# Last-image tail: filler matmuls on the tensor engine, the low-part split of the final tiles moved from VectorE to GpSimd, and a new schedule for the final output tiles

A Trainium2 kernel in raw Bass, reviewed for correctness before it was run.

## The reference

~~~python
import numpy as np
import jax
import jax.numpy as jnp
def _softmax(x, axis=-1):
    return jax.nn.softmax(x, axis=axis)
def _gelu(x):
    return jax.nn.gelu(x, approximate=True)
def _silu(x):
    return jax.nn.silu(x)
def _sigmoid(x):
    return jax.nn.sigmoid(x)
def _layernorm(x, axis=-1, eps=1e-5):
    m = jnp.mean(x, axis=axis, keepdims=True)
    v = jnp.var(x, axis=axis, keepdims=True)
    return (x - m) / jnp.sqrt(v + eps)
def _scatter_add(tgt, idx, src, axis=0):
    return tgt.at[idx].add(src)
def _segment_sum(src, seg, n):
    return jax.ops.segment_sum(src, seg, n)
kernel_name = 'mk_conv_seq_d1_conv_nhwc512_0f6552'
def setup_inputs(seed: int = 0):
    np.random.seed(seed)
    _w = jnp.asarray
    def _rec_inputs():
        import jax
        import jax.numpy as jnp
        _gk = jax.random.key(seed)
        x = -0.0001748 + 1 * jax.random.normal(jax.random.fold_in(_gk, 1), (16, 30, 30, 512), jnp.float32)
        return x
    x = _rec_inputs()
    def _L0_conv_setup():
        import jax, jax.numpy as jnp
        import numpy as np
        D_MODEL = 512
        NUM_HEADS = 8
        BIAS_SIZE = 2 * 30 - 1
        LN_EPS = 1e-05
        def _spatial_bias_matrix(spatial_bias, H, W):
            idx = jnp.arange(H * W)
            hh, ww = (idx // W, idx % W)
            dist = jnp.abs(hh[:, None] - hh[None, :]) + jnp.abs(ww[:, None] - ww[None, :])
            return spatial_bias[:, 0][dist]
        key = jax.random.key(seed)
        ks = jax.random.split(key, 12)
        d = D_MODEL
        s = 1.0 / np.sqrt(d)
        inp = {'x': jax.random.normal(ks[0], (16, 30, 30, d), dtype=jnp.float32), 'wq': jax.random.normal(ks[1], (d, d), dtype=jnp.float32) * s, 'bq': jnp.zeros((d,), jnp.float32), 'wk': jax.random.normal(ks[2], (d, d), dtype=jnp.float32) * s, 'bk': jnp.zeros((d,), jnp.float32), 'wv': jax.random.normal(ks[3], (d, d), dtype=jnp.float32) * s, 'bv': jnp.zeros((d,), jnp.float32), 'wo': jax.random.normal(ks[4], (d, d), dtype=jnp.float32) * s, 'bo': jnp.zeros((d,), jnp.float32), 'ln_gamma': jnp.ones((d,), jnp.float32), 'ln_beta': jnp.zeros((d,), jnp.float32), 'spatial_bias': jax.random.normal(ks[5], (BIAS_SIZE, BIAS_SIZE), dtype=jnp.float32) * 0.02}
        return inp
    _L0_conv_all = _L0_conv_setup()
    _L0_conv_in = {k: v for k, v in _L0_conv_all.items() if k in ('wq', 'bq', 'wk', 'bk', 'wv', 'bv', 'wo', 'bo', 'ln_gamma', 'ln_beta', 'spatial_bias', )}
    del _L0_conv_all
    return {
        "x": x,
        "L0_conv_wq": _L0_conv_in["wq"],
        "L0_conv_bq": _L0_conv_in["bq"],
        "L0_conv_wk": _L0_conv_in["wk"],
        "L0_conv_bk": _L0_conv_in["bk"],
        "L0_conv_wv": _L0_conv_in["wv"],
        "L0_conv_bv": _L0_conv_in["bv"],
        "L0_conv_wo": _L0_conv_in["wo"],
        "L0_conv_bo": _L0_conv_in["bo"],
        "L0_conv_ln_gamma": _L0_conv_in["ln_gamma"],
        "L0_conv_ln_beta": _L0_conv_in["ln_beta"],
        "L0_conv_spatial_bias": _L0_conv_in["spatial_bias"],
    }
def reference(x, L0_conv_wq, L0_conv_bq, L0_conv_wk, L0_conv_bk, L0_conv_wv, L0_conv_bv, L0_conv_wo, L0_conv_bo, L0_conv_ln_gamma, L0_conv_ln_beta, L0_conv_spatial_bias):
    import jax
    import jax.numpy as jnp
    def _L0_conv_ref(x, wq, bq, wk, bk, wv, bv, wo, bo, ln_gamma, ln_beta, spatial_bias):
        import jax, jax.numpy as jnp
        import numpy as np
        D_MODEL = 512
        NUM_HEADS = 8
        BIAS_SIZE = 2 * 30 - 1
        LN_EPS = 1e-05
        def _spatial_bias_matrix(spatial_bias, H, W):
            idx = jnp.arange(H * W)
            hh, ww = (idx // W, idx % W)
            dist = jnp.abs(hh[:, None] - hh[None, :]) + jnp.abs(ww[:, None] - ww[None, :])
            return spatial_bias[:, 0][dist]
        B, H, W, d_model = x.shape
        S = H * W
        d_k = d_model // NUM_HEADS
        x_seq = x.reshape(B, S, d_model)
        def proj(w, b):
            return (x_seq @ w + b).reshape(B, S, NUM_HEADS, d_k).transpose(0, 2, 1, 3)
        q = proj(wq, bq)
        k = proj(wk, bk)
        v = proj(wv, bv)
        scores = jnp.einsum('bhqd,bhkd->bhqk', q, k) / jnp.sqrt(jnp.float32(d_k))
        scores = scores + _spatial_bias_matrix(spatial_bias, H, W)[None, None]
        attn = jax.nn.softmax(scores, axis=-1)
        ctx = jnp.einsum('bhqk,bhkd->bhqd', attn, v)
        ctx = ctx.transpose(0, 2, 1, 3).reshape(B, S, d_model)
        out = ctx @ wo + bo
        resid = out + x_seq
        mu = jnp.mean(resid, axis=-1, keepdims=True)
        var = jnp.mean((resid - mu) ** 2, axis=-1, keepdims=True)
        out = (resid - mu) * jax.lax.rsqrt(var + LN_EPS) * ln_gamma + ln_beta
        return out.reshape(B, H, W, d_model)
    def _gn(v, G=32, eps=1e-5):
        B_, H_, W_, C_ = v.shape
        g = v.reshape(B_, H_, W_, G, C_ // G)
        m = jnp.mean(g, axis=(1, 2, 4), keepdims=True)
        s = jnp.var(g, axis=(1, 2, 4), keepdims=True)
        return ((g - m) / jnp.sqrt(s + eps)).reshape(v.shape)
    def _ln_c(v, eps=1e-6):
        m = jnp.mean(v, axis=-1, keepdims=True)
        s = jnp.var(v, axis=-1, keepdims=True)
        return (v - m) / jnp.sqrt(s + eps)
    def _ln_t(v, eps=1e-5):
        m = jnp.mean(v, axis=-1, keepdims=True)
        s = jnp.var(v, axis=-1, keepdims=True)
        return (v - m) / jnp.sqrt(s + eps)
    def _to_tokens(v):
        B_, H_, W_, C_ = v.shape
        return v.reshape(B_, H_ * W_, C_)
    def _from_tokens(t, like):
        return t.reshape(like.shape)
    x = _L0_conv_ref(x, L0_conv_wq, L0_conv_bq, L0_conv_wk, L0_conv_bk, L0_conv_wv, L0_conv_bv, L0_conv_wo, L0_conv_bo, L0_conv_ln_gamma, L0_conv_ln_beta, L0_conv_spatial_bias)
    return x
_drawn_inputs = setup_inputs
def setup_inputs(seed=0):
    import zlib
    import numpy as np
    out = dict(_drawn_inputs(seed))
    spreads = {'L0_conv_bq': (0.0, 0.8),
     'L0_conv_bk': (0.0, 2.0),
     'L0_conv_bv': (0.0, 0.1),
     'L0_conv_bo': (0.0, 0.1),
     'L0_conv_ln_gamma': (1.0, 0.2),
     'L0_conv_ln_beta': (0.0, 0.1)}
    factors = {'L0_conv_spatial_bias': 39.002}
    for name, (base, spread) in spreads.items():
        noise = np.random.default_rng([zlib.crc32(name.encode()), seed]).standard_normal(out[name].shape)
        drawn = base * np.exp(spread * noise) if base else spread * noise
        out[name] = jnp.asarray(drawn.astype(out[name].dtype))
    for name, factor in factors.items():
        out[name] = (out[name] * factor).astype(out[name].dtype)
    return out
~~~

## The kernel before

This version passed the check below.

Parts that the change does not touch are left out, as marked.

~~~python
from contextlib import ExitStack
import concourse.bass as bass
from concourse import mybir
F32 = mybir.dt.float32
F32R = mybir.dt.float32r
ALU = mybir.AluOpType
ACT = mybir.ActivationFunctionType
B, GRID, D, HEADS = 16, 30, 512, 8
S = GRID * GRID
DK = D // HEADS
TT = 128
FULL = S // TT
REST = S - FULL * TT
REST_ROWS = REST * B
NT = FULL + 1
HALF = S // 2
QUAD = 32
BLOCKS = -(-HALF // QUAD)
SK = BLOCKS * QUAD
KT = D // 128
PAIRS = HEADS // 2
PER_PAIR = GRID // 2
UNITS = PAIRS * PER_PAIR
PER_GROUP = 5
PAIR_GROUPS = -(-PER_PAIR // PER_GROUP)
GROUPS = PAIRS * PAIR_GROUPS
BIAS = 2 * GRID - 1
WIN = HALF // GRID + 2 * (PER_PAIR - 1)
EPS = 1e-5
BIG = 3.0e38
CLAMP = 80.0
PARTS = 3
TERMS = [(0, 0), (0, 1), (1, 0)]
KEY, QUERY = 0, 1
NEEDS = {0: (0, 1, 2), HALF // (2 * GRID): (3,)}
PIECES = [(KEY, 0), (KEY, 1), (QUERY, 0), (QUERY, 1)]
AHEAD = 6
RING = 7
STATS = 4
SLOTS = 4
END = UNITS + 10
PV_UNITS = [6, 10, 16, 20, 26, 30, 36, 40, 46, 50, 56, 60]
SPLIT_UNITS = [-3, -1, 3, 5, 9, 13, 15]
REST_UNIT = 3
LOAD_X = [19, 21, 25, 28, 31, 33, 35, 37]
X_UNITS = [26, 28, 30, 33, 35, 37, 39, 41]
STAGE_SLOT = [0, 1, 2, 3, 0, 1, 0]
STAGES = 4
LOADS = {5: (1, 0), 7: (1, 1), 9: (1, 2), 11: (1, 3), 21: (2, 0), 23: (2, 1), 25: (2, 2), 27: (2, 3),
         35: (3, 0), 37: (3, 1), 39: (3, 2), 41: (3, 3), 56: (4, 0), 57: (4, 1), 58: (4, 2), 59: (4, 3)}
FINAL_UNITS = [54, 54, 58, 58, 62, 62, 64, 64]
FINAL_EVICT = [57, 57, 61, 61, 64, 65, 66, 67]
def pv_groups(u):
    return [g for g, at in enumerate(PV_UNITS) if at == u]
def pieces(p, js=range(4)):
    return [("piece", p, j) for j in js]
def value(t):
    return ("value", t)
def out(t):
    return ("out", t)
GAPS = {2: [out(0)] + pieces(1, (2,)), 4: [out(1)] + pieces(1, (3,)), 8: [out(2)] + pieces(2, (0,)), 12: [out(3)] + pieces(2, (1,)),
        14: [out(4)] + pieces(2, (2,)), 18: [out(5)] + pieces(2, (3,)), 22: [out(6)] + pieces(3, (0,)), 24: pieces(3, (2, 1)),
        28: pieces(3, (3,)), 32: [value(0), value(1)], 34: [value(2)], 38: [value(3), value(4)], 42: [value(5), value(6)],
        44: pieces(4, (0,)), 48: pieces(4, (1, 2)), 52: pieces(4, (3,)), 54: pieces(5, (0,)), 58: pieces(5, (1,))}
SEQUENCE = [item for u in sorted(GAPS) for item in GAPS[u]]
EVICT = {item: u + (2 if n and item[0] != "out" else 1) for u in GAPS for n, item in enumerate(GAPS[u])}
XB = 128
X_BLOCKS = XB // QUAD
X_TILES = -(-S // XB)
BANK = {item: n % 2 for n, item in enumerate(SEQUENCE)}
EARLY = [j for j in range(4) if ("piece", PAIRS + 1, j) in SEQUENCE]
PROLOGUE = [("first_xt", t) for t in range(NT)] + pieces(4) + [value(t) for t in range(NT)] + pieces(5, EARLY) + [("bv_wo", 0)]
PROLOGUE_STEPS = {-6: [value(0), value(1), value(2)], -4: [value(3), value(4), value(5)],
                  -2: [value(6), value(7)] + pieces(5, EARLY) + [("bv_wo", 0)]}
def bank_of(item):
    if item[0] in ("first_xt", "final"):
        return item[1] % 2
    if item[0] == "bv_wo":
# ... lines 79 to 104 left out
BANKS = 2
COUNTS = [[len(in_bank(PROLOGUE, bank)), len(in_bank(order(True, False), bank)),
# ... lines 107 to 154 left out
def known(n, least=0):
    return isinstance(n, int) and n <= least
def rows(t):
    return REST_ROWS if t == FULL else TT
def group_of_tile(t):
# ... lines 160 to 177 left out
def attention_layernorm(nc, x, wq, bq, wk, bk, wv, bv, wo, bo, gamma, beta, spatial_bias, out):
    x_t = x.rearrange("b h w d -> b (h w) d")
    out_t = out.rearrange("b h w d -> b (h w) d")
    with ExitStack() as ctx:
        def sb(name, shape, dt=F32):
            return ctx.enter_context(nc.sbuf_tensor(name, shape, dt))
        def sem(name):
            return ctx.enter_context(nc.semaphore(name))
        def dram(name, shape, dt):
            return nc.dram_tensor(name, shape, dt, kind="Internal").ap()
# ... lines 188 to 195 left out
        with nc.sbuf_tensor("last_tokens", [TT, NT, D], F32) as last_tokens:
# ... lines 197 to 205 left out
        with nc.sbuf_tensor("x_turned", [128, 2, D], F32) as x_turned:
# ... lines 207 to 248 left out
        s_ps = ctx.enter_context(nc.psum_tensor("s_ps", [128, 2, 2, 512], F32))
        pv_ps = ctx.enter_context(nc.psum_tensor("pv_ps", [128, 2, 512], F32))
        r_ps = ctx.enter_context(nc.psum_tensor("r_ps", [128, BANKS, 512], F32))
# ... lines 252 to 323 left out
        def first_x(t):
# ... lines 325 to 327 left out
            return turned_flat[0:TT, at:at + D]
        def y_of(t, final):
            return last_tokens[0:rows(t), t, :] if final else y[0:rows(t), t % SLOTS, :]
        def staged(im, t):
            n = rows(t)
            return turned_flat[0:n, t * D:t * D + D] if im is pro else (
                stage[0:n, STAGE_SLOT[t], :] if STAGE_SLOT[t] < 2 else stage_too[0:n, STAGE_SLOT[t] - 2, :])
        def context_of(t):
            if t == FULL:
                return ctx_rest[:, :, :, :].rearrange("p a i b -> p a (i b)")
# ... lines 338 to 342 left out
        def out_no(im, work):
            return FULL * (im.b if work[0] == "final" else im.b - 1) + work[1]
        def columns(half):
            return slice(half * HALF, (half + 1) * HALF)
        @block.sync
        def _(sp):
# ... lines 349 to 371 left out
            for b in range(2):
                for r in range(2):
                    sp.dma_start(v_dram[b, r, HALF:SK, :], stage[0:SK - HALF, 0, :]).then_inc(v_padded, 16)
            def keep_split(kind, first, rest, src, kept):
                sp.wait_ge(lo_done[first], 1)
                for part in range(2):
                    sp.dma_start(w_split[0, :, kind, part, :, :], w_sb[:, kind, part, :, :].bitcast(F32)).then_inc(kept, 16)
                sp.wait_ge(lo_done[rest], 1)
                for p in range(1, PAIRS):
                    for part in range(2):
                        sp.dma_start(w_split[p, :, kind, part, :, :],
                                     src[:, part, :, 128 * p - 128:128 * p].bitcast(F32)).then_inc(kept, 16)
            keep_split(KEY, "wk0", "wk", wk_split, wk_kept)
            sp.dma_start(raw_wo, by_rows(wo)).then_inc(wo_raw, 16)
# ... lines 386 to 396 left out
            def rest_values(b):
                sp.wait_ge(v_rest_kept, 16)
                sp.dma_start(v_dram[b % 2, 1, HALF - REST:HALF, :], v_rest[:, b, :]).then_inc(v_rest_in, 16)
            def load_x(b, t, a):
                n = x_rows(t)
# ... lines 402 to 409 left out
            def store(im, work):
# ... lines 411 to 417 left out
                else:
                    sp.dma_start(out_t[b, t * TT:t * TT + TT, :], y_of(t, final)).then_inc(stored[t % SLOTS], 16)
            def body(im, u):
                for work in im.evicted(u):
# ... lines 422 to 471 left out
        def _(pe):
            def bank_wait(im, use):
                bank, n = bank_of(use), im.use(use)
                if not known(n):
                    pe.wait_ge(bank_free[bank], n)
            def first_xt(t):
                use = ("first_xt", t)
                bank, tile, n = bank_of(use), first_x(t), rows(t)
                bank_wait(pro, use)
                pe.wait_ge(first_x_in[t], 16 * REST if t == FULL else 16)
                for k in range(KT):
                    last = pe.transpose(r_ps[:, bank, k * TT:k * TT + n], tile[0:n, 128 * k:128 * k + 128], ident[0:n, 0:n])
                last.then_inc(bank_full[bank], 1)
            def first_xt_ready(t):
                use = ("first_xt", t)
                pe.wait_ge(bank_free[bank_of(use)], pro.use(use) + 1)
            def piece(im, p, j):
                kind, half = PIECES[j]
                use = ("piece", p, j)
                bank, pair = bank_of(use), im.pair(p)
                bank_wait(im, use)
                if im is pro and j == 0:
                    first_xt_ready(NT - 2)
                    first_xt_ready(NT - 1)
                if p == PAIRS and im is not pro:
                    pe.wait_ge(x_lo, X_TILES * im.b + x_tiles_to(HALF * (half + 1)))
                if half == 0:
                    if known(pair):
                        pe.wait_ge(lo_done[("wk0", "wq0")[kind]], 1)
                    else:
                        pe.wait_ge(w_in[kind], 16 * pair)
                for k in range(KT):
                    for i, (a, c) in enumerate(TERMS):
# ... lines 505 to 507 left out
            def value_tile(im, t):
                bank = bank_of(("value", t))
                n, at = rows(t), TT * t
                bank_wait(im, ("value", t))
                if im is not pro:
                    pe.wait_ge(x_lo, X_TILES * im.b + x_tiles_to(at + TT))
                elif t == 0:
                    pe.wait_ge(lo_done["wv"], 1)
                for k in range(KT):
                    for i, (a, c) in enumerate(TERMS):
                        last = pe.matmul(r_ps[0:n, bank, :], rest_xt[:, a, k, :] if t == FULL else xt[:, a, k, at:at + n], wv_sb[:, c, k, :],
                                         start=(k == 0 and i == 0), stop=(k == KT - 1 and i == PARTS - 1))
                last.then_inc(bank_full[bank], 1)
            def bv_through_wo(im):
                use = ("bv_wo", 0)
                bank = bank_of(use)
                bank_wait(im, use)
                pe.wait_ge(bv_widened, KT)
                pe.wait_ge(wo_raw, 16)
                for k in range(KT):
                    last = pe.matmul(r_ps[0:TT, bank, :], bv_wide[:, k, :], raw_wo[:, k, :], start=(k == 0), stop=(k == KT - 1))
                last.then_inc(bank_full[bank], 1)
            def out_tile(im, work):
                t = work[1]
                bank = bank_of(work)
                bank_wait(im, work)
                if work[0] == "final":
                    pe.wait_ge(final_lo, t + 1)
                else:
                    pe.wait_ge(split_lo, out_no(im, work) + 1)
                for k in range(KT):
                    for i, (a, c) in enumerate(TERMS):
                        last = pe.matmul(r_ps[0:rows(t), bank, :], ctx_split[:, t % 2, a, k, 0:rows(t)], wo_sb[:, c, k, :],
                                         start=(k == 0 and i == 0), stop=(k == PAIRS - 1 and i == PARTS - 1))
                last.then_inc(bank_full[bank], 1)
            def work_on(im, work):
                if work[0] == "first_xt":
                    first_xt(work[1])
                elif work[0] == "piece":
                    piece(im, work[1], work[2])
                elif work[0] == "value":
                    value_tile(im, work[1])
                elif work[0] == "bv_wo":
                    bv_through_wo(im)
                else:
                    out_tile(im, work)
            def scores(im, u):
                p, v = divmod(u, PER_PAIR)
                unit = im.unit(u)
                if v in NEEDS:
                    of = im if p else pro if im.first else Image(im.b - 1, first=im.b == 1)
                    for bank in range(BANKS):
                        mine = pieces(p or PAIRS, [j for j in NEEDS[v] if p != 1 or j not in EARLY])
                        mine = [of.use(use) + 1 for use in mine if bank_of(use) == bank]
                        if mine:
                            pe.wait_ge(bank_free[bank], max(mine))
                        elif p == 1 and v == 0:
                            pe.wait_ge(bank_free[bank], im.start(bank))
                if not known(unit, 1):
                    pe.wait_ge(scores_min, 2 * (unit - 1))
                for a in range(2):
                    q0 = GRID * (2 * v + a)
                    for r in range(2):
                        row = 2 * QUAD * a + QUAD * r
                        for head in range(2):
                            d = slice(DK * head, DK * head + DK)
                            last = pe.matmul(s_ps[row:row + QUAD, u % 2, head, 0:HALF], q_sb[d, p % 2, q0:q0 + QUAD],
                                             k_sb[d, p % 2, columns(r)], start=True, stop=True, skip_group_check=True)
                last.then_inc(scores_full, 1)
            def context(im, g):
                p, gi = divmod(g, PAIR_GROUPS)
                n, group = group_units(g), im.group(g)
                pe.wait_ge(turned, im.unit(PER_PAIR * p + PER_GROUP * gi + n))
                if gi == 0:
                    pe.wait_ge(v_in[p % 2], 64 * (PAIRS // 2 * im.b + p // 2 + 1))
                if not known(group):
                    pe.wait_ge(ctx_kept, group)
                for j in range(BLOCKS):
                    for a in range(2):
                        half = slice(2 * QUAD * a, 2 * QUAD * a + 2 * QUAD)
                        for head in range(2):
                            d = slice(DK * head, DK * head + DK)
                            last = pe.matmul(pv_ps[d, a, 0:n * GRID].rearrange("d (u w) -> d u w", u=n),
                                             values[half, p % 2, j, d],
                                             prob_t[half, g % 2, 0:n, head, QUAD * j:QUAD * j + GRID],
                                             start=(j == 0), stop=(j == BLOCKS - 1), skip_group_check=True)
                last.then_inc(pv_full, 1)
            pe.wait_ge(ident_ok, 1)
            for t in range(NT):
                work_on(pro, ("first_xt", t))
            for work in pieces(4):
                work_on(pro, work)
            pe.wait_ge(q_cleared, 1)
            def body(im, u):
                if u % 2 == 0:
                    for x in (u + AHEAD, u + AHEAD + 1):
                        if im.live(x):
                            scores(im, x)
                if u < 0:
                    for work in PROLOGUE_STEPS.get(u, []):
                        work_on(pro, work)
                    return
                for of, g in im.groups(u):
                    context(of, g)
                for work in im.background(u):
                    work_on(im, work)
            images(pe, body)
        @block.scalar
        def _(act):
            def weight_hi(name, dst, src, scale=1.0):
                nc.scalar.activation(dst, src, ACT.Copy, scale=scale).then_inc(hi_done[name], 1)
            def by_rows(w):
                return w.rearrange("(t p) n -> p t n", p=128)
            def next_weights(kind, p):
                act.dma_start(w_sb[:, kind, :, :, :].bitcast(F32), w_split[(p + 1) % PAIRS, :, kind]
                              ).then_inc(w_in[kind], 16)
            def first_hi_of(t):
                m, bank = rows(t), bank_of(("first_xt", t))
                act.wait_ge(bank_full[bank], pro.use(("first_xt", t)) + 1)
                turned_x = r_ps[:, bank, 0:KT * TT].rearrange("p (k t) -> p k t", k=KT)[:, :, 0:m]
                if t == FULL:
                    nc.scalar.activation(xt[:, 0, :, FULL * TT:S], turned_x[:, :, 0:m:B], ACT.Copy)
                    nc.scalar.activation(rest_xt[:, 0, :, :], turned_x, ACT.Copy).then_inc(first_hi, 1)
                else:
                    nc.scalar.activation(xt[:, 0, :, t * TT:t * TT + m], turned_x, ACT.Copy).then_inc(first_hi, 1)
            def keep_piece(im, p, j):
                kind, half = PIECES[j]
# ... lines 635 to 639 left out
                dst, bias = (q_sb, bq_col) if kind == QUERY else (k_sb, bk_col)
                nc.scalar.activation(dst[:, p % 2, columns(half)], r_ps[:, bank, 0:HALF], ACT.Identity,
                                     bias=bias[:, p % PAIRS:p % PAIRS + 1]).then_inc(bank_free[bank], 1)
                if half and not (im is pro and p == PAIRS) and not (im.last and p == PAIRS - 1):
                    next_weights(kind, p)
            def stage_value(im, t):
                use = ("value", t)
                bank = bank_of(use)
                n = rows(t)
                if im is pro and t == 0:
                    act.wait_ge(lo_done["wq"], 1)
# ... lines 651 to 659 left out
                act.wait_ge(bank_full[bank], im.use(use) + 1)
                nc.scalar.activation(staged(im, t), r_ps[0:n, bank, :], ACT.Copy).then_inc(bank_free[bank], 1)
                act.wait_ge(bank_free[bank], im.use(use) + 1)
                act.nop(nofuse=True).then_inc(v_staged, 1)
# ... lines 664 to 697 left out
            def keep_context(im, g):
# ... lines 699 to 708 left out
                nc.scalar.activation(
                    ctx_sb[:, p, q0:q0 + n * 2 * GRID].rearrange("d (u a w) -> d u a w", u=n, a=2),
                    pv_ps[:, :, 0:n * GRID].rearrange("d a (u w) -> d u a w", u=n), ACT.Copy).then_inc(ctx_kept, 1)
            def final_split(im, t):
                m = rows(t)
                if t == FULL:
# ... lines 715 to 718 left out
                act.wait_ge(bank_full[bank_of(use)], im.use(use) + 1)
                nc.scalar.activation(ctx_split[:, t % 2, 0, :, 0:m], context_of(t), ACT.Copy).then_inc(final_hi, 1)
            q_scale = -float(DK) ** -0.5
            act.dma_start(raw_wq[:, :, 0:128], by_rows(wq)[:, :, 0:128]).then_inc(wq0_raw, 16)
# ... lines 723 to 790 left out
        def _(dve):
            pitch = grid.ap[0][0]
            centre = (GRID + 1) * BIAS + GRID - 1
            def quadrant(n):
# ... lines 795 to 797 left out
                dve.wait_ge(grid_made, n + 1)
                nc.vector.tensor_scalar(to, by_distance, -1.0, None, ALU.mult).then_inc(grid_made, 1)
            def weight_lo(name, dst, hi, src, scale=1.0):
                dve.wait_ge(hi_done[name], 1)
                nc.vector.scalar_tensor_tensor(out=dst, in0=src, scalar=scale, in1=hi.bitcast(F32), op0=ALU.mult,
                                               op1=ALU.subtract).then_inc(lo_done[name], 1)
            def first_lo_of(t):
                use = ("first_xt", t)
# ... lines 806 to 817 left out
            def turn_x(im, t):
# ... lines 819 to 823 left out
                if n >= 2:
                    dve.wait_ge(x_lo, n - 1)
                nc.vector.transpose(out=x_turned[:, t % 2, 0:width], in_=x_nat[:, x_slot(t), 0:width]).then_inc(x_turn, 1)
            def biased_scores(im, u):
                unit, v = im.unit(u), u % PER_PAIR
# ... lines 829 to 838 left out
            def turn(im, u):
# ... lines 840 to 847 left out
                if v % PER_GROUP == 0 and not known(group, 1):
                    dve.wait_ge(pv_full, group - 1)
                nc.vector.transpose(out=prob_t[:, g % 2, v % PER_GROUP, :, :].rearrange("p h k -> p (h k)"),
                                    in_=prob[:, im.unit(u) % RING, :, :].rearrange("p h k -> p (h k)")).then_inc(turned, 1)
            def out_sum(im, work):
                t, final = work[1], work[0] == "final"
                y = y_of(t, final)
                i, m, n = t % SLOTS, rows(t), out_no(im, work) + 1
                bank, use = bank_of(work), im.use(work)
                dve.wait_ge(bank_full[bank], use + 1)
                if final:
                    dve.wait_ge(final_bias, t + 1)
                else:
                    dve.wait_ge(res_bias, n)
                nc.vector.tensor_tensor(y, r_ps[0:m, bank, :], y, ALU.add).then_inc(bank_free[bank], 1)
                dve.wait_ge(bank_free[bank], use + 1)
                nc.vector.bn_stats(stats[0:m, i, :], y).then_inc(stats_done, 1)
                dve.wait_ge(stats_done, n)
                nc.vector.bn_aggr(mean_var[0:m, i, :], stats[0:m, i, :]).then_inc(mean_done, 1)
                dve.wait_ge(mean_done, n)
                nc.vector.scalar_tensor_tensor(out=y, in0=y, scalar=mean_var[0:m, i, 0:1], in1=gamma_all[0:m, :],
                                               op0=ALU.subtract, op1=ALU.mult).then_inc(centred, 1)
            def out_norm(im, work):
                t, n = work[1], out_no(im, work) + 1
                i, m, y = t % SLOTS, rows(t), y_of(t, work[0] == "final")
                dve.wait_ge(centred, n)
                dve.wait_ge(rstd_done, n)
                nc.vector.scalar_tensor_tensor(out=y, in0=y, scalar=rstd[0:m, i:i + 1], in1=beta_all[0:m, :],
                                               op0=ALU.mult, op1=ALU.add).then_inc(shifted, 1)
            def final_split(im, t):
                m, src = rows(t), context_of(t)
                dve.wait_ge(final_hi, t + 1)
                nc.vector.tensor_tensor(ctx_split[:, t % 2, 1, :, 0:m], src, ctx_split[:, t % 2, 0, :, 0:m].bitcast(F32),
                                        ALU.subtract).then_inc(final_lo, 1)
            q_scale = -float(DK) ** -0.5
            dve.wait_ge(line_in, 16)
            nc.vector.memset(grid[:, 0:2 * BIAS], 0.0).then_inc(grid_made, 1)
            weight_lo("wk0", w_sb[:, KEY, 1, :, :], w_sb[:, KEY, 0, :, :], raw_wk[:, :, 0:128])
            for t in range(NT):
                first_lo_of(t)
                if t == 1:
                    weight_lo("wq0", w_sb[:, QUERY, 1, :, :], w_sb[:, QUERY, 0, :, :], raw_wq[:, :, 0:128], q_scale)
                if t % 2:
                    quadrant(t // 2)
            dve.wait_ge(columns_in, 48)
            nc.vector.tensor_scalar(bq_col[:, :], bq_col[:, :], q_scale, None, ALU.mult).then_inc(bq_scaled, 1)
            weight_lo("wv", wv_sb[:, 1, :, :], wv_sb[:, 0, :, :], raw_wv)
            weight_lo("wk", wk_split[:, 1], wk_split[:, 0], raw_wk[:, :, 128:D])
            weight_lo("wq", wq_split[:, 1], wq_split[:, 0], raw_wq[:, :, 128:D], q_scale)
            dve.wait_ge(ident_ok, 1)
            for k in range(KT):
                nc.vector.tensor_scalar(bv_wide[:, k, :], ident[:, 0:TT], 0.0, bv_col[:, k:k + 1], ALU.mult, ALU.add
                                        ).then_inc(bv_widened, 1)
            dve.wait_ge(lo_done["wv"], 1)
            dve.wait_ge(window_made, 1)
            nc.vector.memset(prob[:, :, :, HALF:SK], 0.0).then_inc(prob_cleared, 1)
            dve.wait_ge(prob_cleared, 1)
            def body(im, u):
# ... lines 906 to 912 left out
                if u < 0:
                    if u == -3:
                        weight_lo("wo", wo_sb[:, 1, :, :], wo_sb[:, 0, :, :], raw_wo)
                    if u == -1:
                        dve.wait_ge(small_in, 16 * 3)
                        use = ("bv_wo", 0)
                        bank = bank_of(use)
                        dve.wait_ge(bank_full[bank], pro.use(use) + 1)
                        nc.vector.tensor_tensor(bo_all[:, :], r_ps[0:TT, bank, :], bo_all[:, :], ALU.add
                                                ).then_inc(bank_free[bank], 1)
                        dve.wait_ge(bank_free[bank], pro.use(use) + 1)
                        dve.wait_ge(lo_done["wo"], 1)
                    return
                for work in im.evicted(u):
                    if work[0] in ("out", "final"):
                        out_sum(im, work)
                for work in im.out_tiles(u - 2) + im.finals(u - 1):
                    out_norm(im, work)
                for t in range(NT):
                    if im.last and FINAL_UNITS[t] - 1 == u:
                        final_split(im, t)
            images(dve, body)
        @block.gpsimd
        def _(pool):
            nc.gpsimd.memset(ident[:, :], 0.0).then_inc(ident_zero, 1)
            nc.gpsimd.memset(minus_half, -0.5).then_inc(ident_zero, 1)
            nc.gpsimd.memset(eps_col, EPS).then_inc(ident_zero, 1)
            nc.gpsimd.memset(minus_one[:, :], -1.0).then_inc(ident_zero, 1)
            pool.wait_ge(ident_zero, 4)
            nc.gpsimd.affine_select(out=ident[:, :], in_=ident[:, :], compare_op=ALU.not_equal, fill=1.0, base=0,
                                    pattern=[[-1, 128]], channel_multiplier=1).then_inc(ident_ok, 1)
            nc.gpsimd.memset(chunk, 0.0).then_inc(chunk_cleared, 1)
            nc.gpsimd.memset(q_sb[:, :, S:S + 2], 0.0).then_inc(q_cleared, 1)
            nc.gpsimd.memset(stage[:, :, :], 0.0).then_inc(pad_cleared, 1)
            pool.wait_ge(chunk_in, 64)
            mirrored = bass.AP(tensor=chunk.tensor, offset=chunk.offset + GRID - 1,
                               ap=[[chunk.ap[0][0], 128], [BIAS, WIN], [-1, GRID]])
            nc.gpsimd.tensor_copy(window[:, :, :], mirrored).then_inc(window_made, 1)
            def leads(im, x):
                s, n = im.unit(x) // 2 % STATS, im.unit(x) // 2 + 1
                pool.wait_ge(exp_done, 4 * n)
                if known(n, 1):
                    pool.wait_ge(window_made, 1)
                else:
                    pool.wait_ge(weight_done, n - 1)
                for a in range(4):
                    c = a ^ 1
                    nc.gpsimd.tensor_copy(other[QUAD * a:QUAD * a + QUAD, s, :, :], own[QUAD * c:QUAD * c + QUAD, s, :, :]
                                          ).then_inc(exchanged, 1)
                pool.wait_ge(exchanged, 4 * n)
                nc.gpsimd.tensor_tensor(lead[:, s, :], own[:, s, 0, :], other[:, s, 0, :], ALU.subtract
                                        ).then_inc(lead_found, 1)
                pool.wait_ge(lead_found, n)
                nc.gpsimd.tensor_scalar(lead[:, s, :], lead[:, s, :], CLAMP, None, ALU.min).then_inc(lead_bound, 1)
            def totals(im, x):
                s, n = im.unit(x) // 2 % STATS, im.unit(x) // 2 + 1
                pool.wait_ge(ratio_done, n)
                nc.gpsimd.tensor_tensor(total[:, s, :], ratio[:, s, :], other[:, s, 1, :], ALU.mult
                                        ).then_inc(other_scaled, 1)
                pool.wait_ge(other_scaled, n)
                nc.gpsimd.tensor_tensor(total[:, s, :], total[:, s, :], own[:, s, 1, :], ALU.add).then_inc(total_done, 1)
                pool.wait_ge(total_done, n)
                nc.gpsimd.tensor_tensor(weight[:, s, :], total[:, s, :], minus_one[:, :], ALU.pow).then_inc(weight_done, 1)
            def split_context(im, work):
                t, m, n = work[1], rows(work[1]), out_no(im, work)
                pool.wait_ge(ctx_kept, GROUPS * (im.b - 1) + GROUPS - PAIR_GROUPS + group_of_tile(t) + 1)
                if t >= 2:
                    use = (work[0], t - 2)
                    pool.wait_ge(bank_full[bank_of(use)], im.use(use) + 1)
                src = context_of(t)
                nc.gpsimd.tensor_copy(ctx_split[:, t % 2, 0, :, 0:m], src).then_inc(split_hi, 1)
                pool.wait_ge(split_hi, n + 1)
                nc.gpsimd.tensor_tensor(ctx_split[:, t % 2, 1, :, 0:m], src, ctx_split[:, t % 2, 0, :, 0:m].bitcast(F32),
                                        ALU.subtract).then_inc(split_lo, 1)
            def x_split_hi(im, t):
                n, m = X_TILES * im.b + t, x_rows(t)
                for half in range(2):
                    if t == (0, HALF // XB)[half]:
                        for j in (half, 2 + half):
                            use = ("piece", PAIRS - 1, j)
                            pool.wait_ge(bank_full[bank_of(use)], im.use(use) + 1)
                pool.wait_ge(x_turn, n + 1)
                turned_x = x_turned[:, t % 2, 0:KT * QUAD * -(-m // QUAD)].rearrange("p (k t) -> p k t", k=KT)[:, :, 0:m]
                nc.gpsimd.tensor_copy(xt[:, 0, :, XB * t:XB * t + m], turned_x).then_inc(x_hi, 1)
            def x_split_lo(im, t):
                n, m = X_TILES * im.b + t, x_rows(t)
                turned_x = x_turned[:, t % 2, 0:KT * QUAD * -(-m // QUAD)].rearrange("p (k t) -> p k t", k=KT)[:, :, 0:m]
                pool.wait_ge(x_hi, n + 1)
                nc.gpsimd.tensor_tensor(xt[:, 1, :, XB * t:XB * t + m], turned_x,
                                        xt[:, 0, :, XB * t:XB * t + m].bitcast(F32), ALU.subtract).then_inc(x_lo, 1)
            def keep_rest(b):
                pool.wait_ge(ctx_kept, GROUPS * (b + 1))
                nc.gpsimd.tensor_copy(ctx_rest[:, :, :, b], ctx_sb[:, :, FULL * TT:S]).then_inc(ctx_rest_kept, 1)
            def add_bias(im, work):
                t, final = work[1], work[0] == "final"
                y = y_of(t, final)
                if final:
                    pool.wait_ge(last_in[t], 16 * REST if t == FULL else 16)
                    nc.gpsimd.tensor_tensor(y, y, bo_all[0:rows(t), :], ALU.add).then_inc(final_bias, 1)
                else:
                    pool.wait_ge(res_in[t % SLOTS], 16 * (slot_uses(t % SLOTS) * (im.b - 1) + t // SLOTS + 1))
                    nc.gpsimd.tensor_tensor(y, y, bo_all[0:rows(t), :], ALU.add).then_inc(res_bias, 1)
            def reciprocal_std(im, work):
                t, n = work[1], out_no(im, work) + 1
                i, m = t % SLOTS, rows(t)
                pool.wait_ge(mean_done, n)
                nc.gpsimd.tensor_tensor(var_eps[0:m, i:i + 1], mean_var[0:m, i, 1:2], eps_col[0:m, :], ALU.add
                                        ).then_inc(eps_done, 1)
                pool.wait_ge(eps_done, n)
                nc.gpsimd.tensor_tensor(rstd[0:m, i:i + 1], var_eps[0:m, i:i + 1], minus_half[0:m, :], ALU.pow
                                        ).then_inc(rstd_done, 1)
            def body(im, u):
# ... lines 1025 to 1028 left out
                if u < 0:
                    if u == -1:
                        use = ("bv_wo", 0)
                        pool.wait_ge(bank_free[bank_of(use)], pro.use(use) + 1)
                    return
                for work in im.out_tiles(u - 1) + im.finals(u):
                    reciprocal_std(im, work)
                for t in range(X_TILES):
                    if X_UNITS[t] == u and not im.last:
                        x_split_hi(im, t)
                        x_split_lo(im, t)
                for work in (im.out_tiles(1) if u == 0 else []) + im.out_tiles(u + 2):
                    add_bias(im, work)
                if u == REST_UNIT and not im.first:
                    keep_rest(im.b - 1)
                if u == UNITS + 1 and im.last:
                    keep_rest(im.b)
                for t in range(FULL):
                    if SPLIT_UNITS[t] == u and not im.first:
                        split_context(im, ("out", t))
                    if SPLIT_UNITS[t] == u - UNITS and not im.last:
                        split_context(Image(im.b + 1), ("out", t))
                for t in range(NT):
                    if u == X_UNITS[-1] + t and im.last:
                        add_bias(im, ("final", t))
            images(pool, body)
class Before:
    def __init__(self, im):
        self.b, self.first = im.b - 1, im.b == 1
    def unit(self, u):
        return self.b * UNITS + u
    def pair(self, p):
        return self.b * PAIRS + p
    def group(self, g):
        return self.b * GROUPS + g
_INS = ["x", "L0_conv_wq", "L0_conv_bq", "L0_conv_wk", "L0_conv_bk", "L0_conv_wv", "L0_conv_bv", "L0_conv_wo",
        "L0_conv_bo", "L0_conv_ln_gamma", "L0_conv_ln_beta", "L0_conv_spatial_bias"]
def kernel(**inputs):
    import numpy as _np
    import concourse.bacc as _bacc
    from concourse import mybir as _mybir
    from concourse.bass_utils import run_bass_kernel_spmd as _run
    nc = _bacc.Bacc("TRN2", target_bir_lowering=False, num_devices=1)
    arrays, args = {}, []
    for name in _INS:
        a = _np.ascontiguousarray(inputs[name])
        arrays[f"in_{name}"] = a
        args.append(nc.dram_tensor(f"in_{name}", a.shape, _mybir.dt.from_np(a.dtype), kind="ExternalInput").ap())
    out = nc.dram_tensor("out", (B, GRID, GRID, D), _mybir.dt.float32, kind="ExternalOutput").ap()
# ... lines 1078 to 1081 left out
~~~

## The change

In the last image the tensor engine has no next image to prepare, so it idles between attention groups and its clock may drop before the final projections. The change adds filler matmuls (`warm`) at chosen units. They write unused results into the two `r_ps` banks from weights and tokens already resident. It also moves the low-part subtraction of the final context tiles from VectorE to GpSimd, to relieve VectorE. The final tiles' matmul and evict units are respaced to fit.

~~~diff
--- before.py
+++ after.py
@@ -47,10 +47,11 @@
 STAGE_SLOT = [0, 1, 2, 3, 0, 1, 0]
 STAGES = 4
 LOADS = {5: (1, 0), 7: (1, 1), 9: (1, 2), 11: (1, 3), 21: (2, 0), 23: (2, 1), 25: (2, 2), 27: (2, 3),
          35: (3, 0), 37: (3, 1), 39: (3, 2), 41: (3, 3), 56: (4, 0), 57: (4, 1), 58: (4, 2), 59: (4, 3)}
-FINAL_UNITS = [54, 54, 58, 58, 62, 62, 64, 64]
-FINAL_EVICT = [57, 57, 61, 61, 64, 65, 66, 67]
+FINAL_UNITS = [55, 55, 60, 60, 62, 63, 64, 65]
+WARM_UNITS = [38, 42, 44, 48, 52, 54, 58]
+FINAL_EVICT = [60, 60, 62, 63, 64, 65, 66, 67]
 def pv_groups(u):
     return [g for g, at in enumerate(PV_UNITS) if at == u]
 def pieces(p, js=range(4)):
     return [("piece", p, j) for j in js]
@@ -539,8 +540,15 @@
                     for i, (a, c) in enumerate(TERMS):
                         last = pe.matmul(r_ps[0:rows(t), bank, :], ctx_split[:, t % 2, a, k, 0:rows(t)], wo_sb[:, c, k, :],
                                          start=(k == 0 and i == 0), stop=(k == PAIRS - 1 and i == PARTS - 1))
                 last.then_inc(bank_full[bank], 1)
+            def warm(im, n):
+                bank = n % BANKS
+                bank_wait(im, ("final", bank))
+                for k in range(KT):
+                    for a, c in TERMS:
+                        pe.matmul(r_ps[:, bank, 0:HALF], w_sb[:, KEY, a, k, :], xt[:, c, k, columns(0)],
+                                  start=(k == 0 and (a, c) == TERMS[0]), stop=(k == KT - 1 and (a, c) == TERMS[-1]))
             def work_on(im, work):
                 if work[0] == "first_xt":
                     first_xt(work[1])
                 elif work[0] == "piece":
@@ -610,8 +618,10 @@
                 for of, g in im.groups(u):
                     context(of, g)
                 for work in im.background(u):
                     work_on(im, work)
+                if im.last and u in WARM_UNITS:
+                    warm(im, WARM_UNITS.index(u))
             images(pe, body)
         @block.scalar
         def _(act):
             def weight_hi(name, dst, src, scale=1.0):
@@ -873,13 +883,8 @@
                 dve.wait_ge(centred, n)
                 dve.wait_ge(rstd_done, n)
                 nc.vector.scalar_tensor_tensor(out=y, in0=y, scalar=rstd[0:m, i:i + 1], in1=beta_all[0:m, :],
                                                op0=ALU.mult, op1=ALU.add).then_inc(shifted, 1)
-            def final_split(im, t):
-                m, src = rows(t), context_of(t)
-                dve.wait_ge(final_hi, t + 1)
-                nc.vector.tensor_tensor(ctx_split[:, t % 2, 1, :, 0:m], src, ctx_split[:, t % 2, 0, :, 0:m].bitcast(F32),
-                                        ALU.subtract).then_inc(final_lo, 1)
             q_scale = -float(DK) ** -0.5
             dve.wait_ge(line_in, 16)
             nc.vector.memset(grid[:, 0:2 * BIAS], 0.0).then_inc(grid_made, 1)
             weight_lo("wk0", w_sb[:, KEY, 1, :, :], w_sb[:, KEY, 0, :, :], raw_wk[:, :, 0:128])
@@ -927,11 +932,8 @@
                     if work[0] in ("out", "final"):
                         out_sum(im, work)
                 for work in im.out_tiles(u - 2) + im.finals(u - 1):
                     out_norm(im, work)
-                for t in range(NT):
-                    if im.last and FINAL_UNITS[t] - 1 == u:
-                        final_split(im, t)
             images(dve, body)
         @block.gpsimd
         def _(pool):
             nc.gpsimd.memset(ident[:, :], 0.0).then_inc(ident_zero, 1)
@@ -983,8 +985,13 @@
                 nc.gpsimd.tensor_copy(ctx_split[:, t % 2, 0, :, 0:m], src).then_inc(split_hi, 1)
                 pool.wait_ge(split_hi, n + 1)
                 nc.gpsimd.tensor_tensor(ctx_split[:, t % 2, 1, :, 0:m], src, ctx_split[:, t % 2, 0, :, 0:m].bitcast(F32),
                                         ALU.subtract).then_inc(split_lo, 1)
+            def final_split(im, t):
+                m, src = rows(t), context_of(t)
+                pool.wait_ge(final_hi, t + 1)
+                nc.gpsimd.tensor_tensor(ctx_split[:, t % 2, 1, :, 0:m], src, ctx_split[:, t % 2, 0, :, 0:m].bitcast(F32),
+                                        ALU.subtract).then_inc(final_lo, 1)
             def x_split_hi(im, t):
                 n, m = X_TILES * im.b + t, x_rows(t)
                 for half in range(2):
                     if t == (0, HALF // XB)[half]:
@@ -1050,8 +1057,10 @@
                         split_context(Image(im.b + 1), ("out", t))
                 for t in range(NT):
                     if u == X_UNITS[-1] + t and im.last:
                         add_bias(im, ("final", t))
+                    if u == FINAL_UNITS[t] - 1 and im.last:
+                        final_split(im, t)
             images(pool, body)
 class Before:
     def __init__(self, im):
         self.b, self.first = im.b - 1, im.b == 1
~~~

## The check

The check is the build for the chip, then a run in the instruction-level simulator with its race detector on. The run must end, and the outputs must be finite and agree with the reference within bounds. The ways it can end:

A. it passes
B. a data race: two accesses to the same memory (SBUF, PSUM or DRAM) that nothing orders, a PSUM bank conflict among them
C. a semaphore race: a wait that different increments can meet, or an increment or clear that is not ordered with a wait and can change what the wait sees
D. deadlock or hang: instructions wait on each other for ever, whether the build finds the cycle, the simulator stops, or the run times out
E. NaN or inf turns up in an output or on the way
F. wrong values: finite, but they differ from the reference by more than the check allows
G. a read of memory that was never written or still holds another tile's data, or an access out of bounds
H. the build refuses the kernel: no space, an operand or instruction that the hardware rules do not allow, or a check of the builder such as low-precision accumulation
I. the chip stops the program with an error

## The review, before the run

**Filler matmuls: operands.** `warm` reads `w_sb[:, KEY, a, k, :]` and `xt[:, c, k, columns(0)]`.
- In the last image the final KEY load is the one for pair 3. PE has already waited for it through `w_in` in `piece(3, 0)` at unit 22, and `next_weights` is skipped for `PAIRS - 1`.
- `xt` is rewritten only under `not im.last`, so it is stable too, provided nothing overlays it. The allocation around `last_tokens` is not shown.
- The output is 128 by 450 fp32, which fits one bank.

**Filler matmuls: the bank.** This place deserves the least trust. `warm` takes `bank = n % BANKS` and calls `bank_wait(im, ("final", bank))`. For every `n` that waits only for the uses before final tile 0 (bank 0) or final tile 1 (bank 1). It never covers a final tile itself. The fillers run as follows:

| Unit | n | Bank |
|---|---|---|
| 38 | 0 | 0 |
| 42 | 1 | 1 |
| 44 | 2 | 0 |
| 48 | 3 | 1 |
| 52 | 4 | 0 |
| 54 | 5 | 1 |
| 58 | 6 | 0 |

- The last piece of the last image is issued at 28 and evicted at 29. The fillers from 38 to 54 therefore find free banks, and their `bank_free` wait orders them after ACT's reads.
- `FINAL_UNITS` starts `[55, 55, 60, 60, ...]` and `FINAL_EVICT` starts `[60, 60, ...]`. Final tile 0 is written to bank 0 at PE unit 55 and read by VectorE's `out_sum` at unit 60.
- The filler at 58 lands between them, in bank 0. Its wait was satisfied before final tile 0 was even issued, so it starts at once.
- In `out_sum`, VectorE's only wait on a PE count is `dve.wait_ge(bank_full[bank], use + 1)`, which final tile 0's own matmul meets at unit 55. The filler carries no `then_inc`.
- Between 55 and 58 PE waits only on `turned` and `ctx_kept` for context group 10. Nothing there waits for VectorE's unit 60.

So the PE write of `r_ps[:, 0, 0:450]` and the VectorE read of `r_ps[0:128, 0, :]` are ordered in neither direction. If the write comes first, its `start` overwrites the first 450 columns of tile 0's projection. If they overlap, the Trainium skill's PSUM page describes a bank collision. The race detector should stop on this before the output comparison.

**Final tiles among themselves.** Final tile 2 at 60 waits for `bank_free[0]` from tile 0's `out_sum`. The later pairs (62/62, 63/63, 64/64, 65/65) likewise wait for an evict in the same unit. Those evicts need only matmuls already issued. No cycle appears.

**Split on GpSimd.**
- It waits for `final_hi >= t + 1`. ACT raises that after its own wait on the matmul of tile `t - 2` (for final tiles 0 and 1, of out tiles 6 and 5), so rewriting `ctx_split[:, t % 2, 1]` is covered transitively.
- `final_lo` still gets one increment per tile, in order, and PE waits for `t + 1`.
- GpSimd runs the splits at 54, 54, 59, 59, 61, 62, 63 and 64. `keep_rest` at 61 precedes tile 7's split at 64.
- Tile 4 needs context group 11, issued at 60. Its split at 61 only has to wait for ACT.
- The operands are SBUF, the same form as `split_context`, so GpSimd touches no PSUM.

**Other counts.**
- `add_bias` for the finals runs at 41 to 48, before the first evict at 60.
- Slots of `stats`, `mean_var` and `rstd` repeat every four tiles. `out_norm` of tile 0 at 61 precedes tile 4's `out_sum` at 64.
- `END` is 70, past the last normalisation at 68.

**Numerics.** The subtraction is unchanged apart from its engine. Filler results are meant to be discarded.

**Repair.** Drop the filler at 58, or make it wait for `bank_free[0]` to count final tile 0's evict. That wait would push it past unit 60.

Chances: A 4%, B 84%, C 1%, D 4%, E 1%, F 4%, G 1%, H 1%, I 0%.

Forecast: B

## The result

The version failed with a data race.

~~~text
RaceCondition: Single-core race (core 0)
READ(xt) without proper synchronization with prior op WRITE(last_tokens) that updates last_in0 to 16, but this READ only waited on last_in0 >= 0. The prior op is SDMA packets on HWDGE queue of SP (qSPDynamicHW) engines 0,1,2,3,4,5,6,7,8,9,10,11,12,13,14,15 (#880 on engine 0).
Prior Instruction I-1599 :  SP DMACopy wait:S[bank_full0]>=239 out=[dt.float32@last_tokens_set:[[4096, 128], [1, 512]]] in=[dt.float32@in_x_set+6912000:[[512, 128], [1, 512]]] queue=qSPDynamicHW mode=Copy oob_is_err=True cce_op=AluOpType.bypass single_packet=False ant_dge_precooked=True  update:S[last_in0]+=16
Current Instruction I-28599 :  PE Matmult wait:S[bank_free0]>=239 out=[dt.float32@r_ps_set:[[1024, 128], [1, 450]]] in=[dt.float32r@xt_set:[[7200, 128], [1, 450]], dt.float32r@w_sb_set:[[2048, 128], [1, 128]]] start_tensor_calc=True stop_tensor_calc=False tile_size=(128, 128) tile_position=(0, 0) 
~~~

## The repair

A later version passed the same check. Against the failing version:

~~~diff
--- before.py
+++ after.py
@@ -43,19 +43,19 @@
 SPLIT_UNITS = [-3, -1, 3, 5, 9, 13, 15]
 REST_UNIT = 3
 LOAD_X = [19, 21, 25, 28, 31, 33, 35, 37]
 X_UNITS = [26, 28, 30, 33, 35, 37, 39, 41]
 STAGE_SLOT = [0, 1, 2, 3, 0, 1, 0]
 STAGES = 4
 LOADS = {5: (1, 0), 7: (1, 1), 9: (1, 2), 11: (1, 3), 21: (2, 0), 23: (2, 1), 25: (2, 2), 27: (2, 3),
          35: (3, 0), 37: (3, 1), 39: (3, 2), 41: (3, 3), 56: (4, 0), 57: (4, 1), 58: (4, 2), 59: (4, 3)}
 FINAL_UNITS = [55, 55, 60, 60, 62, 63, 64, 65]
-WARM_UNITS = [38, 42, 44, 48, 52, 54, 58]
+WARM_UNITS = [38, 42, 44, 48, 52, 54]
 FINAL_EVICT = [60, 60, 62, 63, 64, 65, 66, 67]
 def pv_groups(u):
     return [g for g, at in enumerate(PV_UNITS) if at == u]
 def pieces(p, js=range(4)):
     return [("piece", p, j) for j in js]
 def value(t):
     return ("value", t)
 def out(t):
     return ("out", t)
@@ -540,19 +540,19 @@
                     for i, (a, c) in enumerate(TERMS):
                         last = pe.matmul(r_ps[0:rows(t), bank, :], ctx_split[:, t % 2, a, k, 0:rows(t)], wo_sb[:, c, k, :],
                                          start=(k == 0 and i == 0), stop=(k == PAIRS - 1 and i == PARTS - 1))
                 last.then_inc(bank_full[bank], 1)
             def warm(im, n):
                 bank = n % BANKS
                 bank_wait(im, ("final", bank))
                 for k in range(KT):
                     for a, c in TERMS:
-                        pe.matmul(r_ps[:, bank, 0:HALF], w_sb[:, KEY, a, k, :], xt[:, c, k, columns(0)],
+                        pe.matmul(r_ps[:, bank, :], wo_sb[:, a, k, 0:128], wo_sb[:, c, k, :],
                                   start=(k == 0 and (a, c) == TERMS[0]), stop=(k == KT - 1 and (a, c) == TERMS[-1]))
             def work_on(im, work):
                 if work[0] == "first_xt":
                     first_xt(work[1])
                 elif work[0] == "piece":
                     piece(im, work[1], work[2])
                 elif work[0] == "value":
                     value_tile(im, work[1])
                 elif work[0] == "bv_wo":
~~~

## Which parts matter

Each of these was run through the same check:

- only the part of the repair at lines 52 to 52 (from `WARM_UNITS = [38, 42, 44, 48, 52, 54, 58]`) of the failing version: failed with a data race, as before
- only the part of the repair at lines 549 to 549 (from `pe.matmul(r_ps[:, bank, 0:HALF], w_sb[:, KEY, a, k, :], xt[:, c, k, co`) of the failing version: failed with a data race ("PsumBankConflict: PSUM bank conflict (core 0): DVE READ(r_ps) and the earlier PE WRITE(r_ps) both use PSUM bank 6, partitions 0-31, and nothing orders them: the earlier instruction is PE instruction #24972 and engine DVE is only synchronized with PE instructions through #24960. Two engines may not access one 2048-byte PSUM bank within the same 32-partition quadrant at the same time, reads included and whether or not their bytes overlap (here partitions 0-127 on PE and 0-127 on DVE): the bank is one single-ported RAM per partition and the hardware does no")

## Why

Two independent faults were introduced by the fillers, and the printed message belongs to the first.

**The operand.** `warm` reads `xt[:, c, k, columns(0)]` in the last image. The message shows that bytes of `xt` are also bytes of `last_tokens`, which is declared by a bare `with nc.sbuf_tensor("last_tokens", [TT, NT, D], F32) as last_tokens:`. In the last image SP loads the residual tokens there. The printed copy has source offset 6912000 = 15 * 900 * 512, which is the first tile of image 15.

That DMA waits for `bank_full0>=239`. The filler waits for `bank_free0>=239`, which is the count that `bank_wait(im, ("final", bank))` yields for bank 0. So 239 is the number of bank 0 uses before final tile 0. The order of events is:

1. PE completes the 239th bank 0 use, and SP may issue the DMA.
2. The 239th bank 0 evict raises `bank_free0` to 239, and the filler may start.

Nothing makes PE wait for `last_in` before the printed filler, and `warm` has no `then_inc` that SP could wait for. The read and the write are therefore unordered. The message says so: the read "only waited on last_in0 >= 0". The real readers of `xt` in the last image precede the fillers in PE order, so the old schedule could hand the memory over at that point. The fillers are new readers after the hand-over.

The printed matmul has `start_tensor_calc=True` and writes bank 0 of `r_ps`, so it opens a filler with even `n`. The message does not say which one.

**The bank.** The filler at unit 58 has `n` = 6 and so writes bank 0. Final tile 0 is put there at unit 55 and read by `out_sum` at unit 60. The filler's wait counts only uses before final tile 0, so it starts without regard to that read. The run with only the operand line repaired stopped on this: a `PsumBankConflict` between a DVE read and an earlier PE write of `r_ps`, bank 6. `s_ps` and `pv_ps` take six banks, so bank 6 is `r_ps` bank 0 if allocation follows declaration order. The gap from #24960 to #24972 is 12, the matmul count of one filler (4 `k` by 3 terms). What synchronises DVE up to #24960 is not printed.

**The repair.** The new operands `wo_sb[:, a, k, 0:128]` and `wo_sb[:, c, k, :]` cure the first fault. `wo_sb` is read by the final tiles themselves, so it stays live and is not handed over. Dropping 58 from `WARM_UNITS` cures the second, because every remaining filler precedes final tiles 0 and 1 on PE. Neither change merely silences the check.

Each part alone still failed with a data race, so both are needed. The run with only the unit dropped is reported "as before", and its operands are those of the first fault.

The output widening from `0:HALF` to the whole bank only follows the new operand's width. No run separates replacing `w_sb` from replacing `xt`, and the message names only `xt`. The GpSimd `final_split` and the new `FINAL_UNITS` and `FINAL_EVICT` survive unchanged in the passing version.

## On a chip

By the code, the `xt` race should leave the output right, because filler results are discarded and a final tile's `start` matmul overwrites the bank. The filler at unit 58 is different: it can overwrite final tile 0's projection or overlap its read, and the Trainium skill's "PSUM — Partial Sum Buffer" says such an overlap raises a collision error and gives wrong data. No chip run is shown.

## The review in hindsight

The letter was right, and the bank 0 race it worked out is real: the run with only the operand repaired stopped on it. It was not what stopped the failing version.

The printed fault was passed over at "`xt` is rewritten only under `not im.last`, so it is stable too, provided nothing overlays it." The condition was stated, with the allocation around `last_tokens` named as not shown, and then left open. A visible line bore on it: `last_tokens` is opened by a bare `with`, not through `sb(...)`, which enters its tensor in `ctx` to the end, so its bytes can be given out again. `add_bias` also waits on `last_in[t]` in the last image, which means a DMA must fill `last_tokens` by units 41 to 48, in the span of the fillers. Those two lines made the overlay a suspect as serious as the bank. The DMA's own wait stands in lines left out.

The proposed repair, to drop the filler at 58, was run alone and still failed with a data race.

## What to carry to other kernels

When an instruction is added that reads an old buffer later than any reader before it, look for other tensors that share its bytes and for the point where the memory is handed over. A tensor opened in a scope that ends early is a sign of sharing. A discarded result does not excuse the access: the operands and the destination bank each need an ordering of their own. For a filler in a shared PSUM bank, list every write and read of that bank in program order, and check that its wait counts the last read of the latest real use before it.
